# A change to a kernel

A Trainium2 kernel in raw Bass. Each change is traced through the code before it is run; then its result is given, and at the end why.

## The inputs

From the reference program:

~~~python
kernel_name = 'mk_lm_tower_d1_tok_ids256_r4_a9478b'
~~~

The reference program's inputs, by name, type and shape:

~~~text
x: int32 [128, 128]
L0_tok_emb_table: float32 [25001, 64]
L0_tok_geo_table: float32 [25001, 64]
L0_tok_visit_table: float32 [25001, 24]
L0_tok_w_item: float32 [64, 64]
L0_tok_b_item: float32 [64]
L0_tok_w_geo: float32 [64, 64]
L0_tok_b_geo: float32 [64]
L0_tok_w_visit: float32 [24, 64]
L0_tok_b_visit: float32 [64]
L0_tok_w_fuse: float32 [192, 64]
L0_tok_b_fuse: float32 [64]
L0_tok_ln_gamma: float32 [64]
L0_tok_ln_beta: float32 [64]
L0_attn_Wq: float32 [64, 64]
L0_attn_bq: float32 [64]
L0_attn_Wk: float32 [64, 64]
L0_attn_bk: float32 [64]
L0_attn_Wv: float32 [64, 64]
L0_attn_bv: float32 [64]
L0_attn_Wo: float32 [64, 64]
L0_attn_bo: float32 [64]
L0_ffn_attention_mask: float32 [8, 1, 1, 1024]
L0_ffn_wr: float32 [64, 1]
L0_ffn_br: float32 [1]
L0_ffn_w1: float32 [64, 256]
L0_ffn_b1: float32 [256]
L0_ffn_w2: float32 [256, 64]
L0_ffn_b2: float32 [64]
~~~

## The kernel

This version passes the check below. Parts that the changes do not touch are left out, as marked.

~~~python
from contextlib import ExitStack
import concourse.bass as bass
from concourse import mybir
F32 = mybir.dt.float32
F32R = mybir.dt.float32r
BF16 = mybir.dt.bfloat16
I32 = mybir.dt.int32
ALU = mybir.AluOpType
ACT = mybir.ActivationFunctionType
AX = mybir.AxisListType.X
P = 128
D = 64
VD = 24
FEAT = 2 * D + VD
HEADS = 4
HD = D // HEADS
VC = 32
HID = 4 * D
GB = 4
NG = P // GB
GT = GB * P
ROW = P // HEADS
KEEP = P // 2 - 1
LN_EPS = 1e-5
SCALE = HD ** -0.5
LOWEST = -3.0e38
FIRST = 4
TAIL = P - GB * 4
PARTS = ((0, TAIL), (TAIL, P))
DVE_SUMS = ((0, 16), (16, 8), (24, 8), (32, 8), (40, 8), (48, 8), (TAIL, 8), (P - GB, GB))
POOL_SUMS = ((56, 8), (64, 8), (72, 8), (80, 8), (88, 8), (96, 8), (104, 8), (TAIL + 8, 4))
ACT_SCALES = (1, 2, 3)
STORES = "PPPDDPPPPDDDDPDD"
_COLS = [
# ... lines 35 to 44 left out
PACKED = _at
def build(nc, ids, table, turned, packed, out):
    with ExitStack() as ctx:
        def sb(name, shape, dt=F32):
            return ctx.enter_context(nc.sbuf_tensor(name, shape, dt))
        def sem(name):
            return ctx.enter_context(nc.semaphore(name))
# ... lines 52 to 56 left out
        ident_bf = sb("ident_bf", [P, P], BF16)
        ones = sb("ones", [P, P])
        g_tenth = sb("g_tenth", [P, D])
        b_tenth = sb("b_tenth", [P, D])
# ... lines 61 to 63 left out
        R = sb("R", [P, P, D])
        Y = sb("Y", [P, P, D])
        W = sb("W", [P, P])
        idx = [sb(f"idx{p}", [P, GB], I32) for p in range(2)]
        G = [sb(f"G{p}", [P, GB + 1, FEAT]) for p in range(2)]
# ... lines 69 to 90 left out
        V = [sb(f"V{p}", [P, GB, HEADS, VC]) for p in range(2)]
# ... lines 92 to 103 left out
        table_for = sb("table_for", [1, 3])
        wt_rank = sb("wt_rank", [P, P])
        left = sb("left", [P, P])
        top = sb("top", [P, 8])
        over = sb("over", [P, P])
        equal = sb("equal", [P, P])
        order = sb("order", [P, P])
        room = sb("room", [P, 1])
        coef_t = sb("coef_t", [P, P])
        coef = sb("coef", [P, P])
        psum = ctx.enter_context(nc.psum_tensor("psum", [P, 8, 512], F32))
        bank = [psum[:, n, :] for n in range(8)]
# ... lines 116 to 121 left out
        S = {n: sem(n) for n in (
            "idx_ready", "gv_ready", "gt_ready", "vt_ready", "gt_out", "vt_out", "ig_ready",
            "vi_ready",
            "cat_ready", "catv_ready", "fu_ready", "fused_ready", "ft_ready",
            "st1_ready", "mv1_ready", "ve1_ready", "rs1_ready", "rm1_ready", "c1_ready", "t1_ready", "s1_ready", "c2_ready", "c3_ready",
            "u0_ready", "u_ready", "h1_ready", "st2_ready", "mv2_ready",
            "ve2_ready", "rs2_ready", "x2_ready",
# ... lines 129 to 135 left out
        )}
        wT_ready, vector_step, coefT_ready, cT_ready, coef_ready = (
            sem(n) for n in ("wT_ready", "vector_step", "coefT_ready", "cT_ready", "coef_ready"))
        scaled, summed, pool_scaled, pool_summed = (
            sem(n) for n in ("scaled", "summed", "pool_scaled", "pool_summed"))
        act_scaled = sem("act_scaled")
        stored = sem("stored")
        passed = sem("passed")
        def wait(eng, name, per, g, k=None, alone=False):
            k = per if k is None else k
            if type(g) is int:
                if g < 0:
                    return
                if g >= NG:
                    g, k = NG - 1, per
            eng.wait_ge(S[name], g * per + k)
            if alone and type(g) is not int:
                eng.sem_inc(passed, 1)
        def ends(eng, name, per, g, k=None, alone=False):
            if type(g) is int:
                wait(eng, name, per, g, k, alone)
        def on(g):
            return type(g) is not int or 0 <= g < NG
        def of(tile, g):
            return tile[:, bass.ds(g * GB, GB)]
        def pipeline(eng, step, ahead=2):
            turns = (NG - ahead - FIRST) // 2
            for i in range(-2, FIRST):
                step(i, i % 2, i // 2)
            with eng.Fori(0, turns) as t:
                for odd in range(2):
                    step(t * 2 + (FIRST + odd), odd, t + FIRST // 2)
            for i in range(FIRST + 2 * turns, NG - 2):
                step(i, i % 2, i // 2)
        def late(i):
            return type(i) is int and i >= NG
        def filling(i):
            return type(i) is int and i < 0
        def ffn_bank(d):
            return 1 if late(d + 1) else 6
        Q_BANKS, K_BANKS = (3, 4), (1, 2)
        def two_banks(banks, part=0):
            first, last = banks
            return psum[:, first:last + 1, part * 2 * P:(part + 1) * 2 * P]
        def by_row(tile):
            return tile.rearrange("p (r n) -> p r n", r=2)
        def slot(s):
            at = s % 2 * 2 + s // 2
            return slice(at * P, (at + 1) * P), at
        def wo_bank(e):
            return bank[3] if late(e + 1) else bank[6]
        def items(tile):
            apart = 2 * FEAT + D
            pairs = tile.rearrange("p b f -> p (b f)")[:, 0:2 * apart].rearrange(
                "p (j r) -> p j r", j=2)
            return pairs[:, :, 0:2 * FEAT].rearrange("p j (b f) -> p j b f", b=2)[:, :, :, 0:D]
        def in_pairs(tile):
            return tile[:, :, :].rearrange("p (j b) d -> p j b d", j=2)
# ... lines 194 to 199 left out
            def step(i, odd, half):
                c = i
                if on(c):
                    wait(sp, "max_t_ready", 1, c)
                    sp.dma_start(q_s[odd][HD:P:ROW, :].rearrange("h (b q) -> h b q", b=GB),
                                 max_t[:, :]).then_inc(S["max_row_in"], 16)
# ... lines 206 to 208 left out
            def store(first, count):
                sp.dma_start(out[first:first + count, :, :].rearrange("b t d -> t b d"),
                             R[:, first:first + count, :]).then_inc(stored, 16)
# ... lines 212 to 223 left out
        def _(pool):
            def fetch(g, par):
                wait(pool, "idx_ready", 1, g, alone=True)
                wait(pool, "gt_ready", 1, g - 2, alone=True)
                wait(pool, "gv_ready", 1, g - 2, alone=True)
                wait(pool, "u_ready", 1, g - 2, alone=True)
                for b in range(GB):
                    pool.indirect_dma_start(
                        G[par][:, b, :], None, turned if b >= 2 else table,
                        bass.IndirectOffsetOnAxis(ap=idx[par][:, b:b + 1], axis=0),
                    ).then_inc(gathered[par], 16)
            def rstd(ve, rs, src, dst, g):
                wait(pool, src, 1, g, alone=True)
                pool.tensor_tensor(rs[:, :], ve[:, :], minus_half[:, :], ALU.pow
                                   ).then_inc(S[dst], 1)
            def base(g, par):
                wait(pool, "h1_ready", 1, g - 1, alone=True)
                pool.tensor_tensor(
                    u0[:, :, :], of(valid, g).unsqueeze(2).to_broadcast([P, GB, D]),
                    b_tenth[:, :].unsqueeze(1).to_broadcast([P, GB, D]), ALU.mult
                ).then_inc(S["u0_ready"], 1)
                wait(pool, "u0_ready", 1, g, alone=True)
                pool.tensor_tensor(in_pairs(u), in_pairs(u0), items(G[par][:, :, :]), ALU.add
                                   ).then_inc(S["u_ready"], 1)
            def visit(g, par, g_half):
                pool.wait_ge(gathered[par], g_half * 64 + 64)
                wait(pool, "vt_ready", 1, g - 1, alone=True)
                pool.tensor_copy(gv[:, :, :], G[par][:, 0:GB, 2 * D:FEAT]).then_inc(S["gv_ready"], 1)
# ... lines 252 to 265 left out
            def add_routed(n):
                first, count = POOL_SUMS[n]
                part = slice(first, first + count)
                pool.tensor_tensor(Y[:, part, :], Y[:, part, :],
                                   coef[:, part].unsqueeze(2).to_broadcast([P, count, D]),
                                   ALU.mult).then_inc(pool_scaled, 1)
                pool.wait_ge(pool_scaled, n + 1)
                pool.tensor_tensor(R[:, part, :], R[:, part, :], Y[:, part, :], ALU.add
                                   ).then_inc(pool_summed, 1)
            def weighted(d):
                wait(pool, "x3_ready", 1, d, alone=True)
                wait(pool, "w_ready", 1, d - 1, alone=True)
                pool.tensor_tensor(xw[:, :, :], x3[:, :, :],
                                   w["wr"].unsqueeze(1).to_broadcast([P, GB, D]), ALU.mult
                                   ).then_inc(S["xw_ready"], 1)
            def add_x3(d):
                wait(pool, "x3_ready", 1, d, alone=True)
                pool.tensor_tensor(of(R, d), of(R, d), x3[:, :, :], ALU.add
                                   ).then_inc(S["r_ready"], 1)
            def step(i, odd, half):
# ... lines 286 to 329 left out
            def scale_routed(n):
                act.wait_ge(coef_ready, 1)
                wait(act, "y_ready", 1, TAIL // GB - 1)
                first, count = DVE_SUMS[n]
                for q in range(first, first + count):
                    last = act.activation(Y[:, q, :], Y[:, q, :], ACT.Copy, scale=coef[:, q:q + 1])
                last.then_inc(act_scaled, 1)
# ... lines 337 to 339 left out
            def exponentials(c, h):
                ends(act, "pv_ready", 1, c - 1)
                wait(act, "st_ready", HEADS, c, h + 1)
                act.activation(prob[:, :, h, :], bank[h].rearrange("p (b q) -> p b q", b=GB),
                               ACT.Exp, scale=SCALE).then_inc(S["prob_ready"], 1)
            def hidden(d, m):
                ends(act, "f2_ready", 1, d - 1)
                wait(act, "f1_ready", 4, d)
                act.activation(by_row(hid[:, m, :]), two_banks((ffn_bank(d), ffn_bank(d) + 1), m),
                               ACT.Gelu_apprx_tanh, bias=w["b_1"][:, m:m + 1]
                               ).then_inc(S["hid_ready"], 1)
            def gathered_out(a):
                wait(act, "gt_ready", 1, a)
                act.activation(ig_in[:, :], bank[4][:, :], ACT.Copy).then_inc(S["gt_out"], 1)
            def visits_out(a):
                wait(act, "vt_ready", 1, a)
                act.activation(vi_in[0:GB * VD, :], bank[5][0:GB * VD, 0:P], ACT.Copy
                               ).then_inc(S["vt_out"], 1)
            def item_geo(a):
                wait(act, "ig_ready", 1, a)
                act.activation(by_row(cat[:, :]), two_banks((6, 7)), ACT.Gelu, bias=w["b_ig"]
                               ).then_inc(S["cat_ready"], 1)
            def visit(a):
                wait(act, "vi_ready", 1, a)
                act.activation(catv[:, :], bank[4][:, 0:2 * P], ACT.Gelu, bias=w["b_vi"]
                               ).then_inc(S["catv_ready"], 1)
            def values_out(e):
                wait(act, "pv_ready", 1, e)
                act.activation(pv_t[:, :], bank[5][:, :], ACT.Copy
                               ).then_inc(S["pvt_out"], 1)
            def x2_out(b):
                wait(act, "xt_ready", 1, b)
                ends(act, "v_ready", 1, b - 1)
                act.activation(x2t[:, :], bank[4][:, 0:2 * P], ACT.Copy).then_inc(S["x2t_ready"], 1)
            def fuse(a):
                wait(act, "fu_ready", 1, a)
                ends(act, "ft_ready", 1, a - 1)
                act.activation(fused[:, :], bank[6][:, 0:2 * P], ACT.Gelu, bias=w["b_fu"]
                               ).then_inc(S["fused_ready"], 1)
            def maxima_out(c):
                wait(act, "mt_ready", 1, c)
                ends(act, "max_row_in", 16, c - 1)
                act.activation(max_t[:, :], bank[0][0:GB * HEADS, 0:P], ACT.Copy
                               ).then_inc(S["max_t_ready"], 1)
            def x3_out(d):
                wait(act, "x3t_ready", 1, d)
                act.activation(x3t[:, :], bank[ffn_bank(d) + 1][:, 0:2 * P], ACT.Copy
                               ).then_inc(S["x3t_out"], 1)
            def load_for_ffn():
                act.activation(table_for[0:1, 0:1], ident[0:1, 0:1], ACT.Gelu_apprx_tanh)
            def queries_out(b, odd):
                wait(act, "q_ready", 2, b)
                ends(act, "st_ready", HEADS, b - 2)
                act.activation(by_row(q_s[1 - odd][:, :]), two_banks(Q_BANKS),
                               ACT.Identity, bias=w["b_q"]).then_inc(S["qs_ready"], 1)
            def load_for_exp():
                act.activation(table_for[0:1, 1:2], ident[0:1, 0:1], ACT.Exp)
            def step(i, odd, half):
                a, b, c, e, d = i + 2, i + 1, i, i - 1, i - 2
                if on(e):
                    exponentials(e, 2)
                if on(e):
                    exponentials(e, 3)
                if on(e):
                    exponentials(e, 0)
                if on(e):
                    exponentials(e, 1)
                if on(a):
                    gathered_out(a)
                if on(a):
                    visits_out(a)
                if on(a):
                    item_geo(a)
                if on(a):
                    visit(a)
                if on(e):
                    values_out(e)
                if on(b):
                    x2_out(b)
                if on(a):
                    fuse(a)
                if on(c):
                    maxima_out(c)
                if on(d):
                    x3_out(d)
                if on(d):
                    load_for_ffn()
                if on(b):
                    queries_out(b, odd)
                if on(d):
                    hidden(d, 0)
                if on(d):
                    hidden(d, 1)
            pipeline(act, step)
            exponentials(NG - 3, 2)
            exponentials(NG - 3, 3)
            exponentials(NG - 3, 0)
            exponentials(NG - 3, 1)
            values_out(NG - 3)
            x2_out(NG - 1)
            maxima_out(NG - 2)
            x3_out(NG - 4)
            load_for_ffn()
            queries_out(NG - 1, 0)
            hidden(NG - 4, 0)
            hidden(NG - 4, 1)
            exponentials(NG - 2, 2)
            exponentials(NG - 2, 3)
            exponentials(NG - 2, 0)
            exponentials(NG - 2, 1)
            x3_out(NG - 3)
            values_out(NG - 2)
            load_for_ffn()
            maxima_out(NG - 1)
            hidden(NG - 3, 0)
            hidden(NG - 3, 1)
            load_for_exp()
            exponentials(NG - 1, 0)
            exponentials(NG - 1, 1)
            exponentials(NG - 1, 2)
            exponentials(NG - 1, 3)
            values_out(NG - 1)
            x3_out(NG - 2)
            load_for_ffn()
            hidden(NG - 2, 0)
            hidden(NG - 2, 1)
            scale_routed(1)
            x3_out(NG - 1)
            scale_routed(2)
            hidden(NG - 1, 0)
            hidden(NG - 1, 1)
            scale_routed(3)
        @block.vector
        def _(dve):
            dve.wait_ge(ids_in, 16)
            dve.tensor_scalar(idx_all[:, :], ids_sb[:, :], 0, 25000, ALU.max, ALU.min
                              ).then_inc(ids_ready, 1)
            dve.tensor_scalar(valid[:, :], ids_sb[:, :], 0, None, ALU.not_equal
                              ).then_inc(ids_ready, 1)
            dve.wait_ge(ids_ready, 2)
            dve.tensor_copy(idx[0][:, :], of(idx_all, 0)).then_inc(S["idx_ready"], 1)
            dve.memset(ones[:, :], 1.0)
            dve.wait_ge(consts_in, 16)
            dve.tensor_copy(wo_part[:, 0, :], w["w_o"])
            dve.tensor_copy(ident_bf[:, :], ident)
            dve.tensor_scalar(g_tenth[:, :], w["gamma"], 0.1, None, ALU.mult)
            dve.tensor_scalar(b_tenth[:, :], w["beta"], 0.1, None, ALU.mult
                              ).then_inc(vector_step, 1)
            dve.wait_ge(vector_step, 1)
            dve.tensor_tensor(wo_rest[:, 0, :], w["w_o"], wo_part[:, 0, :], ALU.subtract
                              ).then_inc(vector_step, 1)
            dve.wait_ge(vector_step, 2)
            dve.tensor_copy(wo_part[:, 1, :], wo_rest[:, 0, :]).then_inc(vector_step, 1)
            dve.wait_ge(vector_step, 3)
            dve.tensor_tensor(wo_rest[:, 1, :], wo_rest[:, 0, :], wo_part[:, 1, :], ALU.subtract
                              ).then_inc(vector_step, 1)
            dve.wait_ge(vector_step, 4)
            dve.tensor_copy(wo_part[:, 2, :], wo_rest[:, 1, :]).then_inc(consts_ready, 1)
            setup_steps = 4
            dve.wait_ge(consts_ready, 1)
            dve.wait_ge(zeros_ready, 3)
            def stats(src, st, done, g):
                for b in range(GB):
                    last = dve.bn_stats(st[:, b, :], src(b))
                last.then_inc(S[done], 1)
            def means(st, mv, st_done, mv_done, g):
                wait(dve, st_done, 1, g, alone=True)
                for b in range(GB):
                    last = dve.bn_aggr(mv[:, b, :], st[:, b, :])
                last.then_inc(S[mv_done], 1)
            def variances(mv, ve, mv_done, ve_done, g):
                wait(dve, mv_done, 1, g)
                dve.tensor_scalar(ve[:, :], mv[:, :, 1], LN_EPS, None, ALU.add
                                  ).then_inc(S[ve_done], 1)
            def over_features(column):
                return column.unsqueeze(2).to_broadcast([P, GB, D])
            def center(dst, src, mv, done, g):
                wait(dve, "mv" + done[1:], 1, g)
                dve.tensor_tensor(dst[:, :, :], src, over_features(mv[:, :, 0]), ALU.subtract
                                  ).then_inc(S[done], 1)
            def scale(dst, src, rs, done):
                dve.tensor_tensor(dst[:, :, :], src[:, :, :], over_features(rs[:, :]), ALU.mult
                                  ).then_inc(S[done], 1)
            def kept(g):
                return lambda s: R[:, bass.ds(g * GB + s, 1), :].rearrange("p b d -> p (b d)")
            ft = bank[5][:, 0:GB * D].rearrange("p (b d) -> p b d", b=GB)
            n = [setup_steps]
            def done(ins):
                n[0] += 1
                ins.then_inc(vector_step, 1)
                dve.wait_ge(vector_step, n[0])
            def take_weights(part):
                rows = slice(0, PARTS[part][1] - PARTS[part][0])
                dve.wait_ge(wT_ready, part + 1)
                done(dve.tensor_scalar(wt_rank[rows, :], bank[4 * (1 - part)][rows, 0:P],
                                       w["br"][rows, :], None, ALU.add))
            def rounds(part, r0, r1):
                rows = slice(0, PARTS[part][1] - PARTS[part][0])
                for r in range(r0, r1):
                    src = left if r else wt_rank
                    done(dve.max(top[rows, :], src[rows, :]))
                    done(dve.match_replace(left[rows, :], top[rows, :], src[rows, :], LOWEST))
            def select(part):
                rows = slice(0, PARTS[part][1] - PARTS[part][0])
                done(dve.max(top[rows, :], left[rows, :]))
                least = top[rows, KEEP % 8 - 1:KEEP % 8]
                dve.tensor_scalar(over[rows, :], wt_rank[rows, :], least, None, ALU.is_gt)
                done(dve.tensor_scalar(equal[rows, :], wt_rank[rows, :], least, None,
                                       ALU.is_equal))
                dve.tensor_reduce(room[rows, :], over[rows, :], AX, ALU.add, negate=True)
                done(dve.tensor_tensor_scan(order[rows, :], ones[rows, :],
                                            equal[rows, :], 0.0, ALU.mult, ALU.add))
                done(dve.tensor_scalar(room[rows, :], room[rows, :], float(KEEP), None, ALU.add))
                done(dve.scalar_tensor_tensor(order[rows, :], order[rows, :], room[rows, :],
                                              equal[rows, :], ALU.is_le, ALU.mult))
                done(dve.tensor_tensor(order[rows, :], order[rows, :], over[rows, :], ALU.add))
                dve.tensor_tensor(coef_t[rows, :], order[rows, :], wt_rank[rows, :], ALU.mult
                                  ).then_inc(coefT_ready, 1)
            def take_coef(part):
                dve.wait_ge(cT_ready, part + 1)
                first, end = PARTS[part]
                dve.tensor_copy(coef[:, first:end], bank[4][:, 0:end - first]
                                ).then_inc(coef_ready, 1)
                dve.wait_ge(coef_ready, part + 1)
            def add_routed(n):
                first, count = DVE_SUMS[n]
                part = slice(first, first + count)
                if n in ACT_SCALES:
                    dve.wait_ge(act_scaled, ACT_SCALES.index(n) + 1)
                else:
                    dve.tensor_tensor(Y[:, part, :], Y[:, part, :],
                                      coef[:, part].unsqueeze(2).to_broadcast([P, count, D]),
                                      ALU.mult).then_inc(scaled, 1)
                    dve.wait_ge(scaled, n + 1 - sum(m < n for m in ACT_SCALES))
                dve.tensor_tensor(R[:, part, :], R[:, part, :], Y[:, part, :], ALU.add
                                  ).then_inc(summed, 1)
            def ffn_out(d):
                wait(dve, "f2_ready", 1, d)
                dve.tensor_tensor(
                    of(Y, d), bank[ffn_bank(d) + 1][:, 0:GB * D].rearrange("p (b d) -> p b d", b=GB),
                    w["b2"].unsqueeze(1).to_broadcast([P, GB, D]), ALU.add
                ).then_inc(S["y_ready"], 1)
            def residual(d):
                wait(dve, "wo_ready", 1, d)
                dve.tensor_tensor(of(R, d), of(R, d),
                                  wo_bank(d)[:, 0:GB * D].rearrange("p (b d) -> p b d", b=GB),
                                  ALU.add).then_inc(S["h2_ready"], 1)
            def maxima(c, heads):
                for h in heads:
                    wait(dve, "s_ready", HEADS, c, h + 1)
                    dve.tensor_reduce(neg_max[:, GB * h:GB * h + GB],
                                      bank[h].rearrange("p (b k) -> p b k", b=GB),
                                      AX, ALU.max, negate=True).then_inc(S["max_ready"], 1)
            pv = bank[5][:, :].rearrange("p (b h d) -> p b h d", b=GB, h=HEADS)
            def next_indices(n, odd):
                dve.tensor_copy(idx[1 - odd][:, :], of(idx_all, n)
                                ).then_inc(S["idx_ready"], 1)
            def norm2(b):
                wait(dve, "rs2_ready", 1, b)
                ends(dve, "xt_ready", 1, b - 1)
                wait(dve, "c2_ready", 1, b)
                scale(x2, c2, rs2, "x2_ready")
            def norm3(d):
                wait(dve, "rs3_ready", 1, d)
                ends(dve, "r_ready", 1, d - 1)
                ends(dve, "x3t_ready", 1, d - 1)
                wait(dve, "c3_ready", 1, d)
                scale(x3, c3, rs3, "x3_ready")
            def sums(e):
                wait(dve, "pb_ready", 1, e)
                dve.reciprocal(rsum[:, :, :], pv[:, :, :, HD]).then_inc(S["rsum_ready"], 1)
            def divide(e):
                wait(dve, "rsum_ready", 1, e)
                ends(dve, "ot_ready", 1, e - 1)
                dve.tensor_tensor(
                    o[:, :, 0:D].rearrange("p b (h d) -> p b h d", h=HEADS), pv[:, :, :, 0:HD],
                    rsum[:, :, :].unsqueeze(3).to_broadcast([P, GB, HEADS, HD]), ALU.mult
                ).then_inc(S["o_ready"], 1)
            def keys_out(b, odd):
                wait(dve, "k_ready", 2, b)
                ends(dve, "st_ready", HEADS, b - 2)
                dve.tensor_scalar(by_row(k_s[1 - odd][:, :]), two_banks(K_BANKS), w["b_k"],
                                  None, ALU.add).then_inc(S["ks_ready"], 1)
            def attention_out(e):
                wait(dve, "ot_ready", 1, e)
                dve.tensor_copy(o_t[:, :], bank[0][:, 0:2 * P].bitcast(BF16)
                                ).then_inc(S["o_t_ready"], 1)
            def with_gamma(a):
                wait(dve, "c1_ready", 1, a)
                dve.tensor_tensor(t1[:, :, :], c1[:, :, :],
                                  g_tenth[:, :].unsqueeze(1).to_broadcast([P, GB, D]), ALU.mult
                                  ).then_inc(S["t1_ready"], 1)
            def v_out(b, odd):
                wait(dve, "v_ready", 1, b)
                ends(dve, "pv_ready", 1, b - 2)
                dve.tensor_tensor(
                    V[1 - odd][:, :, :, 0:HD],
                    bank[4][:, 0:GB * D].rearrange("p (b h d) -> p b h d", b=GB, h=HEADS),
                    w["bv"].rearrange("p (h d) -> p h d", h=HEADS).unsqueeze(1).to_broadcast(
                        [P, GB, HEADS, HD]), ALU.add).then_inc(S["v_out"], 1)
            def masked(a):
                wait(dve, "t1_ready", 1, a, alone=True)
                ends(dve, "u_ready", 1, a)
                wait(dve, "rs1_ready", 1, a, alone=True)
                dve.tensor_tensor(rm1[:, :], rs1[:, :], of(valid, a), ALU.mult
                                  ).then_inc(S["rm1_ready"], 1)
            def norm1(a):
                wait(dve, "rm1_ready", 1, a, alone=True)
                scale(s1, t1, rm1, "s1_ready")
            def rows(a):
                wait(dve, "s1_ready", 1, a)
                dve.tensor_tensor(of(R, a), s1[:, :, :], u[:, :, :], ALU.add
                                  ).then_inc(S["h1_ready"], 1)
            def sums3(e):
                wait(dve, "h2_ready", 1, e, alone=True)
                stats(kept(e), st3, "st3_ready", e)
            def route(d):
                wait(dve, "xw_ready", 1, d)
                dve.tensor_reduce(of(W, d), xw[:, :, :], AX, ALU.add
                                  ).then_inc(S["w_ready"], 1)
            def step(i, odd, half):
                a, b, c, e, d = i + 2, i + 1, i, i - 1, i - 2
                if on(i + 3):
                    next_indices(i + 3, odd)
                if on(d):
                    center(c3, of(R, d), mv3, "c3_ready", d)
                if on(b):
                    norm2(b)
                if on(d):
                    norm3(d)
                if on(c):
                    maxima(c, (1,))
                if on(e):
                    sums(e)
                if on(e):
                    divide(e)
                if on(b):
                    keys_out(b, odd)
                if on(e):
                    attention_out(e)
                if on(a):
                    wait(dve, "ft_ready", 1, a, alone=True)
                    stats(lambda s: ft[:, s, :], st1, "st1_ready", a)
                if on(a):
                    means(st1, mv1, "st1_ready", "mv1_ready", a)
                if on(a):
                    variances(mv1, ve1, "mv1_ready", "ve1_ready", a)
                if on(a):
                    center(c1, ft, mv1, "c1_ready", a)
                if on(a):
                    with_gamma(a)
                if on(b):
                    v_out(b, odd)
                if on(a):
                    masked(a)
                if on(a):
                    norm1(a)
                if on(e):
                    residual(e)
                if on(a):
                    rows(a)
                if on(e):
                    sums3(e)
                if on(a):
                    wait(dve, "h1_ready", 1, a, alone=True)
                    stats(kept(a), st2, "st2_ready", a)
                if on(e):
                    means(st3, mv3, "st3_ready", "mv3_ready", e)
                if on(a):
                    means(st2, mv2, "st2_ready", "mv2_ready", a)
                if on(d):
                    ffn_out(d)
                if on(a):
                    variances(mv2, ve2, "mv2_ready", "ve2_ready", a)
                if on(e):
                    variances(mv3, ve3, "mv3_ready", "ve3_ready", e)
                if on(b):
                    maxima(b, (0,))
                if on(b):
                    maxima(b, (2,))
                if on(a):
                    center(c2, of(R, a), mv2, "c2_ready", a)
                if on(b):
                    maxima(b, (3,))
                if on(d):
                    route(d)
            pipeline(dve, step, ahead=3)
            take_weights(0)
            center(c3, of(R, NG - 4), mv3, "c3_ready", NG - 4)
            norm2(NG - 1)
            norm3(NG - 4)
            maxima(NG - 2, (1,))
            sums(NG - 3)
            divide(NG - 3)
            keys_out(NG - 1, 0)
            attention_out(NG - 3)
            rounds(0, 0, 4)
            v_out(NG - 1, 0)
# ... lines 738 to 749 left out
            attention_out(NG - 2)
            rounds(0, 6, KEEP // 8)
            select(0)
            residual(NG - 2)
# ... lines 754 to 776 left out
            take_weights(1)
            rounds(1, 0, KEEP // 8)
            select(1)
            ffn_out(NG - 1)
# ... lines 781 to 790 left out
        def _(pe):
            mm = nc.tensor.matmul
            def keep_busy(columns):
                mm(bank[0][:, 0:columns], ident, wt[:, 0:columns], start=True, stop=True)
# ... lines 795 to 799 left out
            def attention_t(e):
                wait(pe, "o_ready", 1, e)
                wait(pe, "max_t_ready", 1, e + 1)
                for s in range(GB):
                    last = mm(bank[0][:, s * D:(s + 1) * D].bitcast(BF16),
                              o[:, s, :], ident_bf[:, :], start=True, stop=True,
                              is_transpose=True)
                last.then_inc(S["ot_ready"], 1)
            def project(e):
                wait(pe, "o_t_ready", 1, e)
                if late(e + 1):
                    ends(pe, "prob_ready", GB, e)
                else:
                    wait(pe, "hid_ready", 2, e - 1)
                for s in range(GB):
                    for n in range(3):
                        last = mm(wo_bank(e)[:, s * D:(s + 1) * D],
                                  o_t[0:D + 1, s * P:(s + 1) * P], wo_part[0:D + 1, n, :],
                                  start=(n == 0), stop=(n == 2))
                last.then_inc(S["wo_ready"], 1)
            def ffn_second(d):
                wait(pe, "hid_ready", 2, d)
                for s in range(GB):
                    for m in range(2):
                        last = mm(bank[ffn_bank(d) + 1][:, s * D:(s + 1) * D],
                                  hid[:, m, slot(s)[0]], w["w_2"][:, m * D:(m + 1) * D],
                                  start=(m == 0), stop=(m == 1))
                last.then_inc(S["f2_ready"], 1)
            def weights_t(part):
                first, end = PARTS[part]
                wait(pe, "w_ready", 1, end // GB - 1)
                wait(pe, "v_out", 1, NG - 2 + part)
                mm(bank[4 * (1 - part)][0:end - first, 0:P], W[:, first:end], ident,
                   start=True, stop=True, is_transpose=True).then_inc(wT_ready, 1)
            def coefficients(part):
                rows = slice(0, PARTS[part][1] - PARTS[part][0])
                pe.wait_ge(coefT_ready, part + 1)
                mm(bank[4][:, rows], coef_t[rows, :], ident[rows, rows],
                   start=True, stop=True, is_transpose=True).then_inc(cT_ready, 1)
            def values(odd):
                for s in range(GB):
                    for h in range(HEADS):
                        last = mm(bank[5][h * VC:(h + 1) * VC, s * P:(s + 1) * P],
                                  V[1 - odd][:, s, h, :], prob[:, slot(s)[1], h, :],
                                  start=True, stop=True, tile_position=(0, h * VC))
                last.then_inc(S["pv_ready"], 1)
            def values_back(e):
                wait(pe, "pvt_out", 1, e)
                for s in range(GB):
                    last = mm(bank[5][:, s * P:(s + 1) * P], pv_t[:, s * P:(s + 1) * P], ident,
                              start=True, stop=True, is_transpose=True)
                last.then_inc(S["pb_ready"], 1)
            def scores_t(odd, at):
                tok = slice(at * P, (at + 1) * P)
                for h in range(HEADS):
                    rows = slice(ROW * h, ROW * h + ROW)
                    last = mm(bank[h][:, tok], k_s[odd][rows, tok], q_s[odd][rows, tok],
                              start=True, stop=True, tile_position=(ROW * h, 0))
                    if at == GB - 1:
                        last.then_inc(S["st_ready"], 1)
            def gathered_t(a, odd, half):
                pe.wait_ge(gathered[odd], (half + 1) * 64 + 64)
                wait(pe, "v_out", 1, a - 2)
                for s in range(GB):
                    last = mm(bank[4][:, s * P:(s + 1) * P], G[odd][:, s, 0:2 * D], ident,
                              start=True, stop=True, is_transpose=True)
                last.then_inc(S["gt_ready"], 1)
            def visits_t(a):
                wait(pe, "gv_ready", 1, a)
                wait(pe, "c1_ready", 1, a - 1)
                mm(bank[5][0:GB * VD, 0:P], gv[:, :, :].rearrange("p b d -> p (b d)"), ident,
                   start=True, stop=True, is_transpose=True).then_inc(S["vt_ready"], 1)
            def scores(c, odd):
                wait(pe, "ks_ready", 1, c)
                wait(pe, "qs_ready", 1, c)
                wait(pe, "prob_ready", HEADS, c - 1)
                for at in range(GB):
                    tok = slice(at * P, (at + 1) * P)
                    for h in range(HEADS):
                        rows = slice(ROW * h, ROW * h + ROW)
                        last = mm(bank[h][:, tok], q_s[odd][rows, tok], k_s[odd][rows, tok],
                                  start=True, stop=True, tile_position=(ROW * h, 0))
                        if at == GB - 1:
                            last.then_inc(S["s_ready"], 1)
            def item_geo(a):
                wait(pe, "gt_out", 1, a, alone=True)
                wait(pe, "h2_ready", 1, a - 4, alone=True)
                wait(pe, "y_ready", 1, a - 5, alone=True)
                for n in range(2):
                    for r in range(2):
                        rows = slice(r * D, r * D + D)
                        m = (n + r) % 2
                        last = mm(bank[6 + n][m * D:(m + 1) * D, 0:2 * P], w["w_ig"][rows, m * D:(m + 1) * D],
                                  ig_in[rows, n * 2 * P:(n + 1) * 2 * P], start=True, stop=True,
                                  tile_position=(r * D, m * D))
                last.then_inc(S["ig_ready"], 1)
            def visit(a):
                wait(pe, "vt_out", 1, a)
                for n in range(2):
                    last = mm(bank[4][:, n * P:(n + 1) * P],
                              w["w_vi"][0:GB * VD, n * P:(n + 1) * P], vi_in[0:GB * VD, :],
                              start=True, stop=True)
                last.then_inc(S["vi_ready"], 1)
            def values_of(e, odd):
                ends(pe, "prob_ready", GB, e)
                ends(pe, "v_out", 1, e)
                wait(pe, "vt_out", 1, e + 3)
                values(odd)
            def fuse(a):
                wait(pe, "cat_ready", 1, a)
                wait(pe, "catv_ready", 1, a)
                mm(bank[6][:, 0:2 * P], w["w_fv"], catv[:, :], start=True, stop=False)
                for n in range(2):
                    last = mm(bank[6][n * D:(n + 1) * D, 0:2 * P], w["w_f"],
                              cat[:, :].rearrange("p (r s q) -> p s r q", r=2, s=2)[:, n],
                              start=False, stop=True, tile_position=(0, n * D))
                last.then_inc(S["fu_ready"], 1)
            def x2_t(b):
                wait(pe, "x2_ready", 1, b)
                ends(pe, "catv_ready", 1, b + 1)
                for j in range(2):
                    last = mm(bank[4][:, j * P:(j + 1) * P],
                              x2[:, 2 * j:2 * j + 2, :].rearrange("p r d -> p (r d)"),
                              ident, start=True, stop=True, is_transpose=True)
                last.then_inc(S["xt_ready"], 1)
            def x3_t(d):
                wait(pe, "x3_ready", 1, d)
                ends(pe, "cat_ready", 1, d + 4)
                for j in range(2):
                    last = mm(bank[ffn_bank(d) + 1][:, j * P:(j + 1) * P],
                              x3[:, 2 * j:2 * j + 2, :].rearrange("p r d -> p (r d)"),
                              ident, start=True, stop=True, is_transpose=True)
                last.then_inc(S["x3t_ready"], 1)
            def maxima_t(c):
                wait(pe, "max_ready", GB, c)
                mm(bank[0][:, 0:P], neg_max[:, :], ident, start=True, stop=True,
                   is_transpose=True).then_inc(S["mt_ready"], 1)
            def queries(b):
                wait(pe, "x2t_ready", 1, b)
                ends(pe, "max_ready", GB, b - 1)
                for r in range(2):
                    rows = slice(r * D, r * D + D)
                    mm(bank[Q_BANKS[r]][:, 0:2 * P], w["w_q"][rows, :], x2t[rows, :],
                       start=True, stop=True, tile_position=(r * D, 0)
                       ).then_inc(S["q_ready"], 1)
            def keys(b):
                ends(pe, "max_ready", GB, b - 1)
                for r in range(2):
                    rows = slice(r * D, r * D + D)
                    mm(bank[K_BANKS[r]][:, 0:2 * P], w["w_k"][rows, :], x2t[rows, :],
                       start=True, stop=True, tile_position=(r * D, 0)
                       ).then_inc(S["k_ready"], 1)
            def fused_t(a):
                wait(pe, "fused_ready", 1, a)
                wait(pe, "o_ready", 1, a - 3)
                for n in range(2):
                    last = mm(bank[5][:, n * P:(n + 1) * P], fused[:, n * P:(n + 1) * P],
                              ident, start=True, stop=True, is_transpose=True)
                last.then_inc(S["ft_ready"], 1)
            def ffn_first(d):
                wait(pe, "x3t_out", 1, d)
                ends(pe, "fused_ready", 1, d + 4)
                for m in range(2):
                    for r in range(2):
                        rows = slice(r * D, r * D + D)
                        mm(bank[ffn_bank(d) + r][:, m * 2 * P:(m + 1) * 2 * P],
                           w["w_1"][rows, m * P:(m + 1) * P], x3t[rows, :],
                           start=True, stop=True, tile_position=(r * D, 0)
                           ).then_inc(S["f1_ready"], 1)
            def scores_back(c, odd):
                wait(pe, "max_row_in", 16, c)
                wait(pe, "o_t_ready", 1, c - 1)
                wait(pe, "qs_ready", 1, c + 1)
                wait(pe, "ks_ready", 1, c + 1)
                for at in range(GB):
                    scores_t(odd, at)
            def v_product(b):
                wait(pe, "qs_ready", 1, b)
                for j in range(2):
                    last = mm(bank[4][:, j * P:(j + 1) * P], x2t[:, j * P:(j + 1) * P],
                              w["w_v"], start=True, stop=True)
                last.then_inc(S["v_ready"], 1)
            def step(i, odd, half):
                a, b, c, e, d = i + 2, i + 1, i, i - 1, i - 2
                if on(a):
                    gathered_t(a, odd, half)
                if on(a):
                    visits_t(a)
                if filling(i):
                    keep_busy(2 * P)
                if on(c):
                    scores(c, odd)
                if on(a):
                    item_geo(a)
                if on(a):
                    visit(a)
                if filling(i):
                    keep_busy(2 * P)
                if on(e):
                    values_of(e, odd)
                if on(a):
                    fuse(a)
                if filling(i):
                    keep_busy(2 * P)
                if on(b):
                    x2_t(b)
                if on(e):
                    values_back(e)
                if on(d):
                    x3_t(d)
                if on(c):
                    maxima_t(c)
                if on(b):
                    queries(b)
                if on(b):
                    keys(b)
                if on(e):
                    attention_t(e)
                if on(a):
                    fused_t(a)
                if filling(i):
                    keep_busy(2 * P)
                if on(d):
                    ffn_first(d)
                if on(c):
                    scores_back(c, odd)
                if on(b):
                    v_product(b)
                if on(e):
                    project(e)
                if on(d):
                    ffn_second(d)
            pipeline(pe, step)
            scores(NG - 2, 0)
            weights_t(0)
            values_of(NG - 3, 0)
            x2_t(NG - 1)
            values_back(NG - 3)
            x3_t(NG - 4)
            maxima_t(NG - 2)
            queries(NG - 1)
            keys(NG - 1)
            attention_t(NG - 3)
            ffn_first(NG - 4)
            scores_back(NG - 2, 0)
            v_product(NG - 1)
            project(NG - 3)
            ffn_second(NG - 4)
            scores(NG - 1, 1)
            x3_t(NG - 3)
            values_of(NG - 2, 1)
            ffn_first(NG - 3)
            values_back(NG - 2)
            maxima_t(NG - 1)
            attention_t(NG - 2)
            project(NG - 2)
            scores_back(NG - 1, 1)
            ffn_second(NG - 3)
            coefficients(0)
            values_of(NG - 1, 0)
            x3_t(NG - 2)
            values_back(NG - 1)
            ffn_first(NG - 2)
            attention_t(NG - 1)
            project(NG - 1)
            ffn_second(NG - 2)
            x3_t(NG - 1)
            weights_t(1)
            ffn_first(NG - 1)
            ffn_second(NG - 1)
            coefficients(1)
def kernel(x, L0_tok_emb_table, L0_tok_geo_table, L0_tok_visit_table, L0_tok_w_item,
           L0_tok_b_item, L0_tok_w_geo, L0_tok_b_geo, L0_tok_w_visit, L0_tok_b_visit,
           L0_tok_w_fuse, L0_tok_b_fuse, L0_tok_ln_gamma, L0_tok_ln_beta, L0_attn_Wq, L0_attn_bq,
           L0_attn_Wk, L0_attn_bk, L0_attn_Wv, L0_attn_bv, L0_attn_Wo, L0_attn_bo,
           L0_ffn_attention_mask, L0_ffn_wr, L0_ffn_br, L0_ffn_w1, L0_ffn_b1, L0_ffn_w2,
           L0_ffn_b2):
    import numpy as np
    import concourse.bacc as bacc
    from concourse.bass_utils import run_bass_kernel_spmd
    c = {n: np.zeros((P, b - a), np.float32) for n, (a, b) in COL.items()}
    def per_head(wt):
        wide = np.zeros((wt.shape[0], HEADS, ROW), np.float32)
        wide[:, :, :HD] = wt.reshape(wt.shape[0], HEADS, HD)
        return wide.reshape(wt.shape[0], P)
    for n, src in (("w_q", L0_attn_Wq), ("w_k", L0_attn_Wk)):
        c[n][:D] = c[n][D:] = per_head(np.asarray(src).T)
    c["w_v"][:D, :D] = c["w_v"][D:, D:] = np.asarray(L0_attn_Wv).T
    c["w_1"][:D] = c["w_1"][D:] = np.asarray(L0_ffn_w1)
    c["w_ig"][:D, :D] = c["w_ig"][D:, :D] = np.asarray(L0_tok_w_item)
    c["w_ig"][:D, D:] = c["w_ig"][D:, D:] = np.asarray(L0_tok_w_geo)
    for s in range(GB):
        at = (s // 2) * P + (s % 2) * D
        c["w_vi"][s * VD:(s + 1) * VD, at:at + D] = np.asarray(L0_tok_w_visit)
    wf = np.asarray(L0_tok_w_fuse)
    c["w_f"][:] = wf[:P]
    c["w_fv"][:D, :D] = c["w_fv"][D:, D:] = wf[P:]
    c["w_2"][:, :D], c["w_2"][:, D:] = np.asarray(L0_ffn_w2)[:P], np.asarray(L0_ffn_w2)[P:]
    c["w_o"][:D], c["w_o"][D] = np.asarray(L0_attn_Wo).T, np.asarray(L0_attn_bo)
    c["ident"][:] = np.eye(P, dtype=np.float32)
    for n, src in (("gamma", L0_tok_ln_gamma), ("beta", L0_tok_ln_beta), ("bv", L0_attn_bv),
                   ("b2", L0_ffn_b2), ("wr", L0_ffn_wr), ("br", L0_ffn_br)):
        c[n][:] = np.asarray(src).reshape(1, -1)
    c["b_ig"][:D, 0], c["b_ig"][D:, 0] = np.asarray(L0_tok_b_item), np.asarray(L0_tok_b_geo)
    for n, src in (("b_vi", L0_tok_b_visit), ("b_fu", L0_tok_b_fuse)):
        c[n][:D, 0] = c[n][D:, 0] = np.asarray(src)
    for n, src in (("b_q", L0_attn_bq), ("b_k", L0_attn_bk)):
        c[n][:, 0] = per_head(np.asarray(src).reshape(1, D))[0]
    c["b_1"][:, 0], c["b_1"][:, 1] = np.asarray(L0_ffn_b1)[:P], np.asarray(L0_ffn_b1)[P:]
    c["b_k"][HD::ROW] = 1.0
    arrays = {
        "ids": np.ascontiguousarray(np.asarray(x).T),
        "table": np.concatenate([np.asarray(L0_tok_emb_table), np.asarray(L0_tok_geo_table),
                                 np.asarray(L0_tok_visit_table)], axis=1),
        "turned": np.concatenate([np.asarray(L0_tok_geo_table), np.asarray(L0_tok_emb_table),
                                  np.asarray(L0_tok_visit_table)], axis=1),
        "packed": np.concatenate([c[n] for n, _ in _COLS], axis=1),
    }
    nc = bacc.Bacc("TRN2", target_bir_lowering=False, num_devices=1)
    args = [nc.dram_tensor(n, a.shape, mybir.dt.from_np(a.dtype), kind="ExternalInput").ap()
            for n, a in arrays.items()]
    out = nc.dram_tensor("out", (P, P, D), F32, kind="ExternalOutput").ap()
    build(nc, *args, out)
    r = run_bass_kernel_spmd(nc, [arrays], core_ids=[0])
    return r.results[0]["out"]
~~~

## The check

Each version is built for the chip and then run in the instruction-level simulator with its race detector on. The run must end, and the outputs must be finite and agree with the reference within bounds. A version can fail by a data race, a semaphore race, a deadlock, NaN or inf, wrong values, a read of memory that it has not written, or a refusal by the build. The simulator fills memory that was never written with NaN and refuses most reads of bytes that still belong to an earlier tile.

## Change 1, to the kernel above

~~~diff
--- before.py
+++ after.py
@@ -542,19 +542,10 @@
             def select(part):
                 rows = slice(0, PARTS[part][1] - PARTS[part][0])
                 done(dve.max(top[rows, :], left[rows, :]))
-                least = top[rows, KEEP % 8 - 1:KEEP % 8]
-                dve.tensor_scalar(over[rows, :], wt_rank[rows, :], least, None, ALU.is_gt)
-                done(dve.tensor_scalar(equal[rows, :], wt_rank[rows, :], least, None,
-                                       ALU.is_equal))
-                dve.tensor_reduce(room[rows, :], over[rows, :], AX, ALU.add, negate=True)
-                done(dve.tensor_tensor_scan(order[rows, :], ones[rows, :],
-                                            equal[rows, :], 0.0, ALU.mult, ALU.add))
-                done(dve.tensor_scalar(room[rows, :], room[rows, :], float(KEEP), None, ALU.add))
-                done(dve.scalar_tensor_tensor(order[rows, :], order[rows, :], room[rows, :],
-                                              equal[rows, :], ALU.is_le, ALU.mult))
-                done(dve.tensor_tensor(order[rows, :], order[rows, :], over[rows, :], ALU.add))
-                dve.tensor_tensor(coef_t[rows, :], order[rows, :], wt_rank[rows, :], ALU.mult
-                                  ).then_inc(coefT_ready, 1)
+                done(dve.memset(top[rows, KEEP % 8:8], LOWEST))
+                done(dve.match_replace(left[rows, :], top[rows, :], left[rows, :], LOWEST))
+                dve.scalar_tensor_tensor(coef_t[rows, :], left[rows, :], LOWEST, wt_rank[rows, :],
+                                         ALU.is_equal, ALU.mult).then_inc(coefT_ready, 1)
             def take_coef(part):
                 dve.wait_ge(cT_ready, part + 1)
                 first, end = PARTS[part]
@@ -1031,8 +1022,9 @@
                     ffn_second(d)
             pipeline(pe, step)
             scores(NG - 2, 0)
+            wait(pe, "c1_ready", 1, NG - 1)
+            values_of(NG - 3, 0)
             weights_t(0)
-            values_of(NG - 3, 0)
             x2_t(NG - 1)
             values_back(NG - 3)
             x3_t(NG - 4)
~~~

### Trace

1. The diff, hunk by hunk.
 - Hunk 1, `select`: removes the `least`/`over`/`equal`/`room`/`order` chain. It adds a memset of `top[rows, 7:8]`, an in-place `match_replace` on `left`, and a `scalar_tensor_tensor` from `left` and `wt_rank` into `coef_t` that increments `coefT_ready`. Six `done` calls become three, counting the unchanged `dve.max`.
 - Hunk 2, PE tail: a wait on `c1_ready` for group NG - 1 is added, and `values_of(NG - 3, 0)` (bank 5) now precedes `weights_t(0)` (bank 4).

2. Constants. KEEP = 128 // 2 - 1 = 63, so KEEP // 8 = 7 and KEEP % 8 = 7. TAIL = 128 - 16 = 112. Part 0 uses rows 0:112 and part 1 uses rows 0:16. `KEEP % 8:8` is the one column 7, and the old threshold was `top[rows, 6:7]`. NG = 32.

3. Does the new selection keep 63 entries? Part 1 runs `rounds(1, 0, KEEP // 8)`, seven rounds. Each replaces eight entries by LOWEST, 56 in all. `dve.max` then yields ranks 57 to 64. The memset destroys rank 64, and `match_replace` removes ranks 57 to 63: 56 + 7 = 63. For part 0 the printed calls are rounds 0 to 3 and round 6. Rounds 4 and 5 fall in left-out lines that the change does not touch, and the old threshold needed them too.

4. What does the eighth search value, now LOWEST, match? `left` already holds 56 copies of LOWEST. One of them may be matched and replaced by LOWEST, which changes no byte. A no-match would also change nothing. No 64th real entry is lost.

5. Ties are the sharper question, since repeated ids can give equal weights. The old code ranked equal entries by a running count and kept the first `KEEP - over` of them. The new code relies on `match_replace` taking a separate, earliest occurrence for each search value. The Trainium skill does not say this for the instruction. The printed old code depended on separate occurrences as well: had a duplicate in `top` consumed only one position, the seven rounds would have removed fewer than 56 entries and `least` would no longer be rank 63. What is additionally needed is that the occurrence be the earliest one, so that the kept index agrees on a tie across rank 63. This rests on the usual first-match behaviour; a residual doubt remains, confined to ties at the boundary.

6. Is the mask arithmetic right? The argument order of the removed `scalar_tensor_tensor(order, order, room, equal, is_le, mult)` is (in0 op0 scalar) op1 in1. The new call gives (`left` == LOWEST) * `wt_rank`, which is 1 or 0 times the weight. Both the replacement constant and the comparison scalar are LOWEST. The Trainium skill's vector page says that a scalar operand can be an instruction immediate in fp32, and `left` is F32, so -3.0e38 rounds to the same value on both sides. It is finite in fp32, below 3.4e38, so no inf arises. `wt_rank` is never overwritten by the rounds, because r = 0 writes to `left`, so the product uses the true weights.

7. Same-engine ordering. The same page warns that the pipeline drain does not make a read-after-write safe. `done(dve.max(...))` waits before the memset of `top`. `done(dve.memset(...))` waits before `match_replace` reads `top`. `done(dve.match_replace(...))` waits before the last instruction reads `left`. Each new read has its wait. The in-place form on `left` is what rounds with r > 0 already issue, element on element with no offset. All SBUF inputs start at partition 0, so the different-quadrant hazard does not arise.

8. Does the smaller count of `vector_step` increments break anything? `done` computes its target from `n[0]` as it emits, and the increment and the wait are on the same engine, so counts remain paired. No printed line on another engine waits on `vector_step`. `coefT_ready` still gets one increment per part, and `coefficients` waits for `part + 1`.

9. The last instruction of `select(0)` has no wait of its own and now reads `left`; may part 1 overwrite `left` too early? `take_weights(1)` waits `wT_ready` at 2. PE issues `weights_t(1)` after `coefficients(0)`, which waited `coefT_ready` at 1. So that read has completed before `wt_rank`, and then `left`, is rewritten. `coef_t` rows 0:16 are rewritten only after `weights_t(1)`, which follows PE's read in `coefficients(0)`; PE matmuls complete in program order. This closes both.

10. Are the removed intermediates needed elsewhere? `over`, `equal`, `order` and `room` have no other printed reader. `coef_t[rows, :]` is still written over all 128 columns of the rows that PE transposes.

11. Hunk 2, bank 5. Formerly `weights_t(0)` waited `v_out` at 31. DVE issues `v_out(30)` in step 29, after `center(c1, ft, mv1, "c1_ready", a)` for a = 31, so that wait also protected the `ft` reads in bank 5. Moving `values_of(29, 0)` ahead would lose it, but the new `wait(pe, "c1_ready", 1, NG - 1)` asks for 32, the increment of precisely that center. The `stats` reads of `ft` precede it through `st1_ready` and `mv1_ready`.

12. Other users of bank 5 before `values(0)`. DVE `sums(28)` and `divide(28)` stand in step 29 before c1(31), and `fused_t(31)` itself waited `o_ready` for group 28. ACT's `values_out(28)` was waited for by `values_back(28)`. ACT's `visits_out(31)` is covered by `wait(pe, "vt_out", 1, e + 3)`, with 32 clamped to 31, value 32.

13. The data operands of `values_of(29, 0)`: `ends` waits `prob_ready` for group 29 and `v_out` at 30. It reads V[1], written by `v_out(29)`. Neither needed the higher `v_out` value of 31.

14. Bank 4. `weights_t(0)` keeps `w_ready` for group 112 // 4 - 1 = 27 (value 28) and `v_out` at 31, so the last reader, `v_out(30)`, is finished. The next writer, `x2_t(31)`, waits `x2_ready`. DVE produces that in `norm2(31)`, after `take_weights(0)` has read bank 4 and passed its `done`. The order still holds.

15. Can the swap make a cycle? PE's `scores(30, 0)` already waited all of `prob_ready` for 29. c1(31) needs `ft_ready` for 31, issued by `fused_t(31)` in PE step 29. The printed DVE waits before c1 in step 29 need groups served by that step or earlier. None needs `wT_ready` or pv(29). DVE then goes on to `take_weights(0)`, whose `wT_ready` comes after `values_of(29)`, which has no remaining unmet wait. ACT's `exponentials(30)` and DVE's `v_out(31)` want `pv_ready` for 29, which now only comes earlier. No cycle.

16. Forecast. The riskiest new access is the bank 5 write of `values_of(NG - 3, 0)`, closed by the added `c1_ready` wait at 32. The remaining doubt is which occurrence `match_replace` takes on a tie at rank 63, and nothing printed turns that into a fault. The version should agree with the reference and run to the end.

Verdict before the run: it passes the check (chance of passing: 90 in 100).

### Result

The version passed the check. It also gave the right result on a Trainium2 chip.

## Why change 1 passed

A near version failed with a data race:

~~~text
PsumBankConflict: PSUM bank conflict (core 0): PE WRITE(psum) and the earlier DVE READ(psum) both use PSUM bank 5, partitions 0-31, and nothing orders them: the earlier instruction is DVE instruction #1486 and engine PE is only synchronized with DVE instructions through #1476.
Prior Instruction I-1917 : DVE TensorTensor wait:S[mv1_ready]>=32 out=[dt.float32@c1_set:[[256, 128], [1, 256]]] in=[dt.float32@psum_set+2560:[[4096, 128], [1, 256]], dt.float32@mv1_set:[[8, 128], [2, 4], [0, 64]]] op=AluOpType.subtract  update:S[c1_ready]++1
[cut]
~~~

From that version to this one:

~~~diff
--- before.py
+++ after.py
@@ -1023,4 +1023,5 @@
             pipeline(pe, step)
             scores(NG - 2, 0)
+            wait(pe, "c1_ready", 1, NG - 1)
             values_of(NG - 3, 0)
             weights_t(0)
~~~

The easiest place to break was the PE tail, where `values_of(NG - 3, 0)` now runs before `weights_t(0)`. `values(odd)` writes bank 5. DVE's `center(c1, ft, mv1, "c1_ready", a)` for group 31 reads the same bank through `ft`.

In the old order, `weights_t(0)` came first and waited for `v_out` at 31. DVE issues `v_out(30)` in step 29, after that center, so the wait covered the read indirectly. The waits inside `values_of(29, 0)` do not: `v_out` at 30 comes from step 28, and `prob_ready` and `vt_out` do not follow the center.

The added `wait(pe, "c1_ready", 1, NG - 1)` asks for 32, which is the center's own increment. The near version differs only by lacking this line. Its message names a PE write against DVE #1486: bank 5, `wait:S[mv1_ready]>=32`, `update:S[c1_ready]++1`, with PE synchronized only through #1476.

The rule comes from the message and from the Trainium skill's PSUM page: two engines must be ordered per bank and 32-partition quadrant.

The selection also holds: 56 removals plus 7 make KEEP = 63, and each new `done` orders the next read of `top` or `left`.

The trace in hindsight. The forecast was right. Step 11 decided it: it found that the move drops the cover of `v_out` at 31 and that `c1_ready` at 32 restores it. The near version's message confirms exactly that pair. Step 3 left rounds 4 and 5 of part 0 to left-out lines. Step 5 guessed that `match_replace` takes the earliest occurrence; the pass settles that the selection is right for the check's inputs, but whether those include a tie across rank 63 is not shown, so that case stays open.

To carry over. When a PE block moves ahead of another, list what the other block's waits protected indirectly, bank by bank, and check that the moved block now waits for the last reader of the bank it writes.
